# A change to a kernel

A Trainium2 kernel in Tile for eight cores. Each change is traced through the code before it is run; then its result is given, and at the end why.

## The inputs

From the reference program:

~~~python
kernel_name = 'mk_metaformer_d1_conv_nhwc512_r4_652646'
~~~

The reference program's inputs, by name, type and shape, before any split over the cores:

~~~text
x: bfloat16 [1, 32, 128, 128]
L0_conv_z2: bfloat16 [1, 32, 128, 128]
L0_conv_z3: bfloat16 [1, 32, 128, 128]
L0_conv_ln1_w: bfloat16 [32]
L0_conv_ln1_b: bfloat16 [32]
L0_conv_ln2_w: bfloat16 [32]
L0_conv_ln2_b: bfloat16 [32]
L0_conv_ln3_w: bfloat16 [32]
L0_conv_ln3_b: bfloat16 [32]
L0_conv_ln5_w: bfloat16 [32]
L0_conv_ln5_b: bfloat16 [32]
L0_conv_l1_w: bfloat16 [32, 32]
L0_conv_l1_b: bfloat16 [32]
L0_conv_l2_w: bfloat16 [32, 32]
L0_conv_l2_b: bfloat16 [32]
L0_conv_l3_w: bfloat16 [32, 32]
L0_conv_l3_b: bfloat16 [32]
L0_conv_l4_w: bfloat16 [32, 32]
L0_conv_l4_b: bfloat16 [32]
L0_conv_l5_w: bfloat16 [32, 32]
L0_conv_l5_b: bfloat16 [32]
L0_conv_g1_w: bfloat16 [32, 32]
L0_conv_g1_b: bfloat16 [32]
L0_conv_g2_w: bfloat16 [32, 32]
L0_conv_g2_b: bfloat16 [32]
L0_conv_g3_w: bfloat16 [32, 32]
L0_conv_g3_b: bfloat16 [32]
L0_conv_g4_w: bfloat16 [32, 32]
L0_conv_g4_b: bfloat16 [32]
L0_conv_g5_w: bfloat16 [32, 32]
L0_conv_g5_b: bfloat16 [32]
L0_ffn_W_g: bfloat16 [128, 8]
L0_ffn_w1: bfloat16 [8, 128, 512]
L0_ffn_b1: bfloat16 [8, 512]
L0_ffn_w2: bfloat16 [8, 512, 128]
L0_ffn_b2: bfloat16 [8, 128]
~~~

## The kernel

This version passes the check below.

~~~python
import itertools
from concourse import mybir
A = mybir.ActivationFunctionType
PARITY = sum((bin(x).count("1") & 1) << (31 - x) for x in range(32))
I32 = mybir.dt.int32
OP = mybir.AluOpType
BF = mybir.dt.bfloat16
F32 = mybir.dt.float32
AX = mybir.AxisListType
G8 = [list(range(8))]
ROWS = ("core_a", "core_b", "hbm")
PROJ = ["l3", "g3", "l4", "g4", "l1", "g1", "l2", "g2", "g5"]
NORM = [("ln2", 0, 2), ("ln3", 2, 4), ("ln1", 4, 9)]
def input_shard_spec():
    s = (None, None, ROWS, None)
    return {"x": s, "L0_conv_z2": s, "L0_conv_z3": s}
def kernel(tc, ins, outs):
    nc = tc.nc
    V, S, T, P = nc.vector, nc.scalar, nc.tensor, nc.gpsimd
    ins = {k: v[:] for k, v in ins.items()}
    C = {k[len("L0_conv_"):]: v for k, v in ins.items() if k.startswith("L0_conv_")}
    out = outs[0][:]
    def f2(ap):
        return ap.rearrange("p a b -> p (a b)")
    with tc.sbuf_pool(name="sb", bufs=1) as sb, tc.manual_schedule():
        def tl(name, shape, dt=BF):
            return sb.tile(shape, dt, name=name)
        raw = {k: tl("raw_" + k, [128, 4, 128]) for k in ("x", "z2", "z3")}
        wr_ = tl("wraw", [33, 9, 32])
        lnw = tl("lnw", [32, 3])
        lnb = tl("lnb", [32, 3])
        gb = tl("gb", [128, 1])
        w5r = tl("w5r", [128, 4, 32])
        ln5w = tl("ln5w", [128, 4])
        w5 = tl("w5", [32, 32])
        ln5b = tl("ln5b", [32, 1])
        wg = tl("wg", [128, 8])
        b2 = tl("b2", [16, 128])
        b2d = tl("b2d", [16, 2, 128])
        w1r = tl("w1r", [128, 8, 512])
        w1 = tl("w1", [128, 8, 512])
        w2 = tl("w2", [128, 8, 4, 128])
        XT = [2, 1, 1]
        xs = [tl("xs%d" % k, [128, 8, 16, XT[k], 4]) for k in range(3)]
        xr = [tl("xr%d" % k, [128, 8, 16, XT[k], 4]) for k in range(3)]
        zs = tl("zs", [128, 4, 128])
        zr = tl("zr", [128, 4, 128])
        ob = [tl("ob%d" % g, [128, 128]) for g in range(4)]
        full = [tl("full%d" % k, [128, 8, 2, 128]) for k in range(2)]
        S.preload_act_table_set("natural_log_exp_and_others")
        def load(k, src):
            nc.sync.dma_start(out=f2(raw[k][:]), in_=src.rearrange("o c (a g) j -> a (o c) (g j)", a=4))
        def loadw(m):
            nc.sync.dma_start(out=wr_[0:32, m, :], in_=C[PROJ[m] + "_w"])
        def loadb(m, eng=P):
            eng.dma_start(out=wr_[32:33, m, :], in_=C[PROJ[m] + "_b"].unsqueeze(0))
        load("x", ins["x"])
        load("z2", C["z2"])
        load("z3", C["z3"])
        for m in (1, 0):
            loadw(m)
            loadb(m, nc.sync)
        for m in (3, 2):
            loadw(m)
            loadb(m, nc.sync)
        for m in (5, 4, 7, 6):
            loadw(m)
        loadb(7, nc.sync)
        loadw(8)
        loadb(8, nc.sync)
        w1v = ins["L0_ffn_w1"].rearrange("e h f -> h e f")
        nc.sync.dma_start(out=w1r[:, 0:2], in_=w1v[:, 0:2])
        nc.sync.dma_start(out=w1[127:128], in_=ins["L0_ffn_b1"].unsqueeze(0))
        nc.sync.dma_start(out=w1r[:, 2:4], in_=w1v[:, 2:4])
        nc.sync.dma_start(out=w5[:], in_=C["l5_w"])
        nc.sync.dma_start(out=ln5b[:], in_=C["ln5_b"].unsqueeze(1))
        nc.sync.dma_start(out=w1r[:, 4:8], in_=w1v[:, 4:8])
        nc.sync.dma_start(out=wg[:], in_=ins["L0_ffn_W_g"])
        nc.sync.dma_start(out=b2[:], in_=ins["L0_ffn_b2"].unsqueeze(0).broadcast_to([2, 8, 128]))
        pi = tl("pi", [128, 32], I32)
        ci = tl("ci", [128, 32], I32)
        qi = tl("qi", [128, 16], I32)
        par = tl("par", [128, 32], I32)
        P.iota(pi[:], pattern=[[0, 32]], base=0, channel_multiplier=1)
        P.iota(ci[:], pattern=[[1, 32]], base=0, channel_multiplier=0)
        P.iota(par[:], pattern=[[0, 32]], base=PARITY, channel_multiplier=0)
        P.iota(qi[:], pattern=[[-8, 16]], base=0, channel_multiplier=1)
        cw = tl("cw", [33, 3, 4, 32])
        for q, n in enumerate(["ln2", "ln3", "ln1"]):
            P.dma_start(out=lnw[:, q:q + 1], in_=C[n + "_w"].unsqueeze(1))
        for q, n in enumerate(["ln2", "ln3", "ln1"]):
            P.dma_start(out=lnb[:, q:q + 1], in_=C[n + "_b"].unsqueeze(1))
        ones = tl("ones", [128, 128])
        V.memset(ones[:], 1.0)
        junk = tl("junk", [128, 512])
        V.memset(junk[:], 0.0)
        uni = tl("uni", [128, 4, 32])
        V.memset(uni[:], 0.0)
        V.memset(uni[:, :, 0:1], 1.0 / 128)
        p1 = pi[:, 0:1]
        hv = tl("hv", [128, 32], I32)
        pm_ = tl("pm_", [128, 4], I32)
        V.tensor_tensor(hv[:], pi[:], ci[:], OP.bitwise_and)
        V.tensor_scalar(pm_[:, 0:1], p1, 5, None, OP.logical_shift_right)
        V.tensor_tensor(hv[:], par[:], hv[:], OP.logical_shift_left)
        bd4 = tl("bd4", [128, 4])
        V.tensor_tensor(bd4[:], ci[:, 0:4], pm_[:, 0:1].broadcast_to([128, 4]), OP.is_equal)
        V.tensor_scalar(hv[:], hv[:], -2147483648, 0x3F800000, OP.bitwise_and, OP.bitwise_or)
        had = hv[:].bitcast(F32)
        bd1 = tl("bd1", [128, 4, 32])
        V.tensor_copy(bd1[:], bd4[:].unsqueeze(2).broadcast_to([128, 4, 32]))
        hbd = tl("hbd", [128, 4, 32])
        V.tensor_mul(hbd[:], had.unsqueeze(1).broadcast_to([128, 4, 32]), bd1[:])
        V.memset(hbd[:, :, 0:1], 0.0)
        e0 = tl("e0", [128, 2, 16])
        V.tensor_scalar(e0[:, 0], qi[:], 0.0, None, OP.is_equal)
        V.tensor_scalar(e0[:, 1], qi[:], 7.0, None, OP.is_equal)
        ev = tl("ev", [128, 1], F32)
        no0 = tl("no0", [128, 1], F32)
        b4 = tl("b4", [128, 4, 8])
        hs = tl("hs", [32, 32])
        eps = tl("eps", [128, 2], F32)
        V.memset(eps[:, 0:1], 1e-5)
        V.memset(eps[:, 1:2], 1e-6)
        e5, e6 = eps[:, 0:1], eps[:, 1:2]
        selt = tl("selt", [128, 4, 128])
        seltv = selt[:].rearrange("p g (a c) -> p (g a) c", c=32)
        S.mul(cw[32:33], uni[32:33].unsqueeze(1).broadcast_to([1, 3, 4, 32]), 128.0)
        S.copy(seltv, e0[:, 0].unsqueeze(2).broadcast_to([128, 16, 32]))
        S.copy(seltv[:, :, 0], e0[:, 1])
        mi = tl("mi", [128, 16], F32)
        mip = tl("mip", [128, 4, 4])
        mi32 = tl("mi32", [128, 8, 16])
        m128 = mi32[:].rearrange("p r i -> p (r i)")
        bd = tl("bd", [128, 9, 4, 32])
        t1 = tl("t1", [128, 512])
        loadb(5)
        ident = tl("ident", [128, 128])
        xm1 = tl("xm1", [128, 512], F32)
        sel5 = tl("sel5", [16, 4, 4, 32])
        cp = tl("cp", [128, 1], F32)
        k5 = tl("k5", [128, 4, 16, 32])
        wgc = tl("wgc", [128, 8])
        g5 = tl("g5", [128, 512], F32)
        cg = tl("cg", [128, 512], F32)
        x1 = tl("x1", [128, 4, 128], F32)
        tn = tl("tn", [128, 4, 128])
        st = tl("st2", [128, 4, 6], F32)
        mv = tl("mv2", [128, 4, 2], F32)
        rx = tl("rx2", [128, 4], F32)
        def f4(ap):
            return ap.rearrange("p r i t c -> p r (i t c)")
        def f3(ap):
            return ap.rearrange("p r g j -> p r (g j)")
        cc_ = tc.collective(replica_groups=G8, sems=8,
                            shared_outs=[f4(xr[0][:]), f4(xr[1][:]), f4(xr[2][:]), f2(zr[:]), f3(full[0][:]), f3(full[1][:])])
        with cc_ as cc:
          with tc.psum_pool(name="ps1", bufs=1) as ps, tc.sbuf_pool(name="wk", bufs=1) as wk:
            def bank(name, b=None):
                if b is None:
                    return ps.tile([128, 512], F32, name=name, tag="t%d" % next(rot), bufs=1)
                return ps.tile([128, 512], F32, name=name, tag="t%d" % b, bufs=1)
            rot = itertools.cycle(range(7))
            pj = ps.tile([128, 512], F32, name="pj", tag="j", bufs=1)
            def warm(k, n=512):
                for q in range(k):
                    T.matmul(pj[:, 0:n], ones[:], junk[:, 0:n], start=True, stop=True)
            warm(2)
            dd = [bank("d%d" % k, k) for k in (1, 2, 3)]
            def unit(k):
                for q in range(k):
                    T.matmul(dd[q][:], f2(uni[:]), ones[:].unsqueeze(1).broadcast_to([128, 4, 128]), start=True, stop=False)
            def centre(src, n, b, k=1):
                d = dd[b - 1]
                for g in range(k):
                    w = 512 // k
                    T.matmul(d[:, w * g:w * g + w], f2(hbd[:]), f2(src[:])[:, w * g:w * g + w], start=False, stop=(g == k - 1))
                dt = wk.tile([128, 4, 128], BF, name="dt_" + n)
                S.copy(f2(dt[:]), d[:])
                if n == "z3":
                    sq = wk.tile([128, 4, 128], BF, name="sq_" + n)
                    S.activation(f2(sq[:]), d[:], A.Square)
                    return dt, sq
                return dt
            def square(dt, n):
                sq = wk.tile([128, 4, 128], BF, name="sq_" + n)
                V.tensor_mul(f2(sq[:]), f2(dt[:]), f2(dt[:]))
                return sq
            def var(sqs, n, b):
                k = len(sqs)
                v = bank("v_" + n, b)
                for q, sq in enumerate(sqs):
                    for g in range(4):
                        T.matmul(v[32 * g:32 * g + 32, 128 * q:128 * q + 128], f2(b4[:]), sq[:, g, :], start=(q == 0),
                                 stop=(q == k - 1), tile_position=(0, 32 * g))
                ln = wk.tile([128, k, 128], F32, name="ln_" + n)
                S.activation(f2(ln[:]), v[:, 0:128 * k], A.Ln, bias=ev[:])
                rs = wk.tile([128, k, 128], BF, name="rs_" + n)
                S.activation(f2(rs[:]), f2(ln[:]), A.Exp, scale=-0.5)
                return rs
            def select(rs, n, b):
                r = bank("r_" + n, b)
                for g in range(4):
                    T.matmul(r[:, 128 * g:128 * g + 128], selt[:, g, :], rs[:], start=(g == 0), stop=(g == 3))
                return r
            def scale(d, r, n):
                a = wk.tile([128, 4, 128], BF, name="a_" + n)
                V.tensor_mul(f2(a[:]), f2(d[:]), r[:])
                return a
            def foldmm(a, b, k):
                pw = bank("pw%d" % a, k)
                pwv = pw[:, 0:32 * (b - a)].rearrange("p (m c) -> p m c", c=32)
                todo = [(q, max(a, lo), min(b, hi)) for q, (n, lo, hi) in enumerate(NORM) if max(a, lo) < min(b, hi)]
                for q, l, h in todo:
                    T.matmul(pwv[:, l - a:h - a], f2(cw[:, q]), wr_[:, l:h, :], start=(l == a), stop=(h == b))
                return pwv
            def fold(a, b, pwv, eng=V):
                eng.tensor_mul(bd[:, a:b], pwv.unsqueeze(2).broadcast_to([128, b - a, 4, 32]),
                             bd1[:].unsqueeze(1).broadcast_to([128, b - a, 4, 32]))
            xt = raw["x"]
            st0 = wk.tile([128, 4, 6], F32, name="st")
            mv0 = wk.tile([128, 4, 2], F32, name="mv")
            for g in range(4):
                V.bn_stats(st0[:, g, :], xt[:, g, :])
            for g in range(4):
                V.bn_aggr(mv0[:, g, :], st0[:, g, :])
            V.tensor_scalar(hs[:], hbd[0:32, 0], 1.0 / 32, None, OP.mult)
            V.tensor_scalar(pm_[:, 1:2], p1, 31, None, OP.bitwise_and)
            V.tensor_scalar(pm_[:, 2:3], p1, 7, None, OP.bitwise_and)
            V.tensor_scalar(no0[:], pm_[:, 1:2], 0.0, 1.0 / 1024, OP.not_equal, OP.mult)
            V.tensor_scalar(ev[:], pm_[:, 2:3], 7.0, 1e-5, OP.is_equal, OP.max)
            V.tensor_scalar(b4[:], bd1[:, :, 0:8], no0[:], None, OP.mult)
            V.memset(b4[:, :, 7:8], 0.0)
            P.tensor_mul(cw[0:32], hs[:].unsqueeze(1).unsqueeze(1).broadcast_to([32, 3, 4, 32]),
                         lnw[:].unsqueeze(2).unsqueeze(3).broadcast_to([32, 3, 4, 32]))
            P.tensor_copy(cw[0:32, :, :, 0], lnb[:].unsqueeze(2).broadcast_to([32, 3, 4]))
            loadb(4)
            loadb(6)
            P.dma_start(out=w5r[:], in_=C["l5_w"].rearrange("(r a) d -> r a d", a=4).unsqueeze(1).broadcast_to([8, 16, 4, 32]))
            P.dma_start(out=ln5w[:], in_=C["ln5_w"].rearrange("(r a) -> r a", a=4).unsqueeze(1).broadcast_to([8, 16, 4]))
            P.dma_start(out=gb[:], in_=C["l5_b"].unsqueeze(0).unsqueeze(2).broadcast_to([4, 32, 1]))
            P.affine_select(out=ident[:], in_=ones[:], pattern=[[-1, 128]], compare_op=OP.is_equal,
                            fill=0.0, base=0, channel_multiplier=1)
            drop = tl("drop", [128, 128])
            P.affine_select(out=drop[:], in_=ident[:], pattern=[[0, 128]], compare_op=OP.not_equal,
                            fill=-1.0, base=-127, channel_multiplier=1)
            P.memset(drop[:, 127:128], 0.0)
            lx0 = wk.tile([128, 4], F32, name="lx")
            S.activation(lx0[:], mv0[:, :, 1], A.Ln, bias=e6)
            rx0 = wk.tile([128, 4], F32, name="rx")
            S.activation(rx0[:], lx0[:], A.Exp, scale=-0.5)
            unit(3)
            d2 = centre(raw["z2"], "z2", 1)
            d3, s3 = centre(raw["z3"], "z3", 2)
            warm(2)
            xn = wk.tile([128, 4, 128], BF, name="xn")
            for g in range(4):
                V.tensor_scalar(xn[:, g, :], xt[:, g, :], mv0[:, g, 0:1], rx0[:, g:g + 1], OP.subtract, OP.mult)
            s2 = square(d2, "z2")
            dx = centre(xn, "x", 3, 4)
            warm(2)
            rs = var([s2, s3], "z", 4)
            V.tensor_scalar(pm_[:, 3:4], p1, 15, None, OP.bitwise_and)
            V.tensor_tensor(mi[:], ci[:, 0:16], pm_[:, 3:4].broadcast_to([128, 16]), OP.is_equal)
            V.tensor_copy(mip[:], mi[:].rearrange("p (a g) -> p g a", g=4))
            sx = square(dx, "x")
            pwa = foldmm(0, 2, 6)
            fold(0, 2, pwa)
            warm(2)
            rsx = var([sx], "x", 5)
            pwc = foldmm(2, 4, 3)
            fold(2, 4, pwc)
            a2 = scale(d2, select(rs[:, 0], "z2", 0), "z2")
            r_3 = select(rs[:, 1], "z3", 1)
            r_x = select(rsx[:, 0], "x", 2)
            S.preload_act_table_set("exp_and_others")
            def main(a, m, b):
                dst = bank("pr%d" % m, b)
                for g in range(4):
                    o = dst[:].rearrange("p (s i g c) -> p g i s c", s=8, i=4, g=4)[:, g]
                    T.matmul(o, a[:, g, :], bd[:, m].rearrange("p i c -> p (i c)"), start=(g == 0), stop=(g == 3))
                return dst
            def gate(dst, lin, g, name):
                th = wk.tile([128, 512], F32, name="th_" + name)
                S.activation(th[:], g[:], A.Tanh, scale=0.5)
                V.scalar_tensor_tensor(dst.rearrange("p s i c -> p (s i) c"), th[:].rearrange("p (x c) -> p x c", c=4), 1.0,
                                       lin[:].rearrange("p (x c) -> p x c", c=4), OP.add, OP.mult)
            def send(k):
                inc = cc.remote_dma_broadcast_einops(f4(xr[k][:]), f4(xs[k][:]), remote_sem=cc.sems[k],
                                                     rearrange="R p S f -> S p R f")
                cc.wait_inc(cc.sems[k], inc, acquire=[f4(xr[k][:])])
            bk = {}
            pwb = foldmm(4, 6, 6)
            fold(4, 6, pwb)
            warm(1)
            bk[1] = main(a2, 1, 3)
            bk[0] = main(a2, 0, 4)
            ax = scale(dx, r_x, "x")
            a3 = scale(d3, r_3, "z3")
            pwd = foldmm(6, 8, 5)
            bk[5] = main(ax, 5, 6)
            bk[4] = main(ax, 4, 2)
            gate(xs[0][:, :, :, 0, :], bk[0], bk[1], "p2")
            pws = wk.tile([128, 2, 32], BF, name="pws")
            S.copy(pws[:], pwd)
            fold(6, 8, pws[:], P)
            pwe = foldmm(8, 9, 5)
            gate(xs[1][:, :, :, 0, :], bk[4], bk[5], "z12")
            pwt = wk.tile([128, 1, 32], BF, name="pwt")
            S.copy(pwt[:], pwe)
            fold(8, 9, pwt[:], P)
            P.tensor_mul(w5r[:], w5r[:], ln5w[:].unsqueeze(2).broadcast_to([128, 4, 32]))
            wc = tl("wc", [32, 4, 32])
            P.tensor_copy(wc[:], w5[:].unsqueeze(1).broadcast_to([32, 4, 32]))
            P.tensor_scalar(mi32[:], mi[:].unsqueeze(1).broadcast_to([128, 8, 16]), 1.0 / 32, None, OP.mult)
            send(1)
            bk[3] = main(a3, 3, 0)
            bk[2] = main(a3, 2, 1)
            gate(xs[0][:, :, :, 1, :], bk[2], bk[3], "p3")
            send(0)
            bk[7] = main(ax, 7, 3)
            bk[6] = main(ax, 6, 4)
            def k5slab(eng, a):
                eng.tensor_mul(k5[:, a], w5r[:, a].unsqueeze(1).broadcast_to([128, 16, 32]),
                               mip[:].rearrange("p g a -> p (g a)").unsqueeze(2).broadcast_to([128, 16, 32]))
            gate(xs[2][:, :, :, 0, :], bk[6], bk[7], "z13")
            send(2)
            pg = bank("pg", 6)
            T.matmul(pg[:], bd[:, 8].rearrange("p i c -> p (i c)"), f2(ax[:]), start=True, stop=True)
            S.activation(g5[:], pg[:], A.Tanh, scale=0.5)
            S.preload_act_table_set("natural_log_exp_and_others")
            pq = bank("pq")
            for a in range(4):
                T.matmul(pq[:, 0:32], m128, w5r[:, a, :], start=(a == 0), stop=(a == 3))
            V.tensor_sub(w5r[:], w5r[:], pq[:, 0:32].unsqueeze(1).broadcast_to([128, 4, 32]))
            P.tensor_scalar(sel5[:].rearrange("p g a c -> p (g a) c"),
                            mip[0:16].rearrange("p g a -> p (g a)").unsqueeze(2).broadcast_to([16, 16, 32]), 0.5, None, OP.mult)
            k5slab(P, 0)
            k5slab(P, 1)
            def prep(e, eng=S):
                pf = bank("pf")
                T.matmul(pf[:], drop[:], w1r[:, e, :], start=True, stop=True)
                if eng is V:
                    V.tensor_copy(w1[0:127, e], pf[0:127])
                else:
                    S.copy(w1[0:127, e], pf[0:127])
            def zc(t, k, c):
                return t[:, :, :, k, c].rearrange("p r i -> p (r i)")
            zt = wk.tile([128, 4, 128], BF, name="zt")
            for h in range(2):
                ptr = bank("ptr")
                for c in range(2):
                    T.matmul(ptr[:, 128 * c:128 * c + 128], zc(xr[1], 0, 2 * h + c), ident[:], start=(c == 0), stop=(c == 1))
                (V.tensor_copy, S.copy)[h](f2(zt[:, 2 * h:2 * h + 2]), ptr[:, 0:256])
            pk = bank("pk")
            T.matmul(pk[:, 0:1], f2(wc[:]), ln5b[:], start=True, stop=True)
            V.tensor_scalar(cp[:], pk[:, 0:1], gb[:], 0.5, OP.add, OP.mult)
            prep(0)
            pz = [bank("pz%d" % h) for h in range(2)]
            for h in range(2):
                for c in range(2):
                    T.matmul(pz[h][:, 128 * c:128 * c + 128], zc(xr[0], 0, 2 * h + c), zt[:, 2 * h + c, :],
                             start=(c == 0), stop=False)
            for h in range(2):
                for c in range(2):
                    T.matmul(pz[h][:, 128 * c:128 * c + 128], zc(xr[2], 0, 2 * h + c), zc(xr[0], 1, 2 * h + c),
                             start=False, stop=(c == 1))
            V.tensor_scalar(f2(zs[:, 0:2]), pz[0][:, 0:256], 0.25, None, OP.mult)
            S.activation(f2(zs[:, 2:4]), pz[1][:, 0:256], A.Copy, scale=0.25)
            prep(1)
            prep(2)
            prep(3)
            prep(4)
            inc = cc.remote_dma_broadcast_einops(f2(zr[:]), f2(zs[:]), remote_sem=cc.sems[3],
                                                 rearrange="R (S a) f -> S (R a) f")
            m8 = tl("m8", [16, 2], F32)
            P.affine_select(out=m8[:], in_=ones[0:16, 0:2], pattern=[[-8, 2]], compare_op=OP.is_ge, fill=0.0, base=0,
                            channel_multiplier=1)
            P.affine_select(out=m8[:], in_=m8[:], pattern=[[8, 2]], compare_op=OP.is_ge, fill=0.0, base=7,
                            channel_multiplier=-1)
            P.memset(t1[:], 1.0)
            P.tensor_mul(b2d[:], b2[:].unsqueeze(1).broadcast_to([16, 2, 128]), m8[:].unsqueeze(2).broadcast_to([16, 2, 128]))
            P.memset(w2[0:1, 0, 0, 0:1], 0.0)
            P.memset(w2[0:1, 4, 0, 0:1], 0.0)
            w2v = ins["L0_ffn_w2"].rearrange("e (p c) h -> p e c h", c=4)
            nc.sync.dma_start(out=w2[:, 0:4], in_=w2v[:, 0:4])
            nc.sync.dma_start(out=w2[:, 4:8], in_=w2v[:, 4:8])
            P.tensor_scalar(xm1[:], f2(raw["x"][:]), -1.0, None, OP.add)
            cc.wait_inc(cc.sems[3], inc, acquire=[f2(zr[:])])
            k5slab(V, 2)
            k5slab(V, 3)
            warm(2)
            pm = bank("pm")
            for c in range(4):
                T.matmul(pm[:, 0:128], m128, zr[:, c, :], start=(c == 0), stop=(c == 3))
            p5 = bank("p5")
            for g in range(4):
                for c in range(4):
                    T.matmul(p5[:, 128 * g:128 * g + 128], k5[:, c, 4 * g:4 * g + 4, :].rearrange("p i c -> p (i c)"),
                             zr[:, c, :], start=(c == 0 and g == 0), stop=(c == 3 and g == 3))
            d5 = wk.tile([128, 4, 128], BF, name="d5")
            sq5 = wk.tile([128, 4, 128], BF, name="sq5")
            for h in range(2):
                V.tensor_sub(d5[:, 2 * h:2 * h + 2], zr[:, 2 * h:2 * h + 2], pm[:, 0:128].unsqueeze(1).broadcast_to([128, 2, 128]))
                if h == 0:
                    S.activation(sq5[:, 0:2], d5[:, 0:2], A.Square)
                else:
                    V.tensor_mul(sq5[:, 2:4], d5[:, 2:4], d5[:, 2:4])
            pv = bank("pv")
            for c in range(4):
                T.matmul(pv[:, 0:128], m128, sq5[:, c, :], start=(c == 0), stop=(c == 3))
            qq = wk.tile([128, 512], F32, name="qq")
            V.scalar_tensor_tensor(qq[:], g5[:], 1.0, p5[:], OP.add, OP.mult)
            V.tensor_scalar(cg[:], g5[:], 1.0, cp[:], OP.add, OP.mult)
            l5 = wk.tile([128, 128], F32, name="l5")
            S.activation(l5[0:16], pv[0:16, 0:128], A.Ln, bias=eps[0:16, 0:1])
            r5 = wk.tile([16, 128], BF, name="r5")
            S.activation(r5[:], l5[0:16], A.Exp, scale=-0.5)
            prep(5)
            prep(6)
            pr = [bank("pr%d" % k) for k in range(2)]
            for g in range(4):
                T.matmul(pr[g > 0][:, 128 * g:128 * g + 128], sel5[:, g].rearrange("p a c -> p (a c)"), r5[:],
                         start=(g < 2), stop=(g in (0, 3)))
            zz = tl("zz", [128, 512], F32)
            ez = tl("ez", [128, 512], F32)
            u = tl("u", [128, 512], F32)
            H = [slice(0, 128), slice(128, 256), slice(256, 512)]
            h0, h1, h2 = H
            lx = wk.tile([128, 1], F32, name="lx2")
            x1f = f2(x1[:])
            def u_(h):
                V.scalar_tensor_tensor(u[:, h], zz[:, h], 0.0, xm1[:, h], OP.max, OP.add)
            def x1_(h):
                V.scalar_tensor_tensor(x1f[:, h], ez[:, h], 1.0, u[:, h], OP.min, OP.add)
            def warmat(k):
                V.memset(junk[:, 0:2], 0.0)
                warm(k)
            def zz_(h):
                V.tensor_mul(zz[:, h], qq[:, h], pr[h.start > 0][:, h])
            def cg_(h):
                V.tensor_add(zz[:, h], zz[:, h], cg[:, h])
            def ez_(h):
                S.activation(ez[:, h], zz[:, h], A.Exp)
            def stat(g):
                V.bn_stats(st[:, g, :], x1[:, g, :])
            def aggr(g):
                V.bn_aggr(mv[:, g, :], st[:, g, :])
            zz_(h0)
            zz_(h1)
            cg_(h0)
            ez_(h0)
            zz_(h2)
            u_(h0)
            pwg = bank("pwg")
            T.matmul(pwg[:, 0:8], drop[:], wg[:], start=True, stop=True)
            prep(7)
            warm(9)
            x1_(h0)
            cg_(h1)
            ez_(h1)
            stat(0)
            cg_(h2)
            aggr(0)
            S.activation(lx[:], mv[:, 0:1, 1], A.Ln, bias=e5)
            ez_(h2)
            S.activation(rx[:, 0:1], lx[:], A.Exp, scale=-0.5)
            u_(h1)
            x1_(h1)
            S.preload_act_table_set("gelu_and_others")
            V.tensor_scalar(tn[:, 0, :], x1[:, 0, :], mv[:, 0, 0:1], rx[:, 0:1], OP.subtract, OP.mult)
            V.tensor_copy(wgc[:], pwg[:, 0:8])
            stat(1)
            aggr(1)
          vb = tl("vb", [128, 4], F32)
          yb = tl("yb", [128, 4], F32)
          tb = tl("tb", [128, 4], F32)
          acc = tl("acc", [128, 4, 128], F32)
          wr = tl("wr", [128, 4, 8], F32)
          with tc.psum_pool(name="ps3", bufs=1, reuse_waits="tile") as ps, tc.sbuf_pool(name="wk3", bufs=1) as wk:
            def dn(name):
                return ps.tile([128, 4, 128], F32, name=name, tag="dn", bufs=3)
            def misc(name):
                return ps.tile([128, 4, 128], F32, name=name, tag="misc", bufs=1)
            def tokens(gs):
                n = len(gs)
                pt = misc("pt")
                for q, g in enumerate(gs):
                    T.matmul(pt[:, q, :], tn[:, g, :], ident[:], start=(q == 0), stop=(q == n - 1))
                V.tensor_copy(t1[0:127, 128 * gs[0]:128 * (gs[0] + n)], f2(pt[0:127, 0:n, :]))
            wb = wk.tile([128, 4, 8], BF, name="wb")
            P.memset(wb[:], 0.0)
            def router(gs):
                k, n = gs[0], len(gs)
                G = slice(k, k + n)
                W = [128, n, 8]
                def t(name, sh=W):
                    return wk.tile(sh, F32, name=name + str(k))
                pl = misc("pl")
                for q, g in enumerate(gs):
                    T.matmul(pl[:, 0, 8 * q:8 * q + 8], t1[:, 128 * g:128 * g + 128], wgc[:], start=(q == 0), stop=(q == n - 1))
                mx, sh, th, mk, den, ex, sm = t("mx"), t("sh"), t("th"), t("mk"), t("den"), t("ex"), t("sm", [128, n])
                lg = pl[:, 0, 0:8 * n].rearrange("p (g e) -> p g e", g=n)
                for q in range(n):
                    V.max(mx[:, q, :], lg[:, q, :])
                yield
                V.tensor_sub(sh[:], lg, mx[:, :, 0:1].broadcast_to(W))
                yield
                S.activation(th[:], sh[:], A.Tanh, scale=0.5)
                V.tensor_tensor(mk[:], lg, mx[:, :, 1:2].broadcast_to(W), OP.is_ge)
                yield
                V.tensor_scalar(den[:], th[:], -1.0, 1.0, OP.mult, OP.add)
                yield
                V.reciprocal(den[:], den[:])
                yield
                V.scalar_tensor_tensor(ex[:], th[:], 1.0, den[:], OP.add, OP.mult)
                yield
                V.reduce_sum(sm[:], ex[:], axis=AX.X)
                V.tensor_mul(ex[:], ex[:], mk[:])
                yield
                V.reciprocal(sm[:], sm[:])
                yield
                V.tensor_mul(wr[:, G], ex[:], sm[:].unsqueeze(2).broadcast_to(W))
                yield
                V.tensor_copy(wb[:, G], wr[:, G])
            def stats(gs, h, eng):
                G = slice(gs[0], gs[0] + len(gs))
                if h:
                    u_(h)
                    yield
                    x1_(h)
                    yield
                    for g in gs:
                        stat(g)
                        yield
                    for g in gs:
                        aggr(g)
                    yield
                V.tensor_scalar(vb[:, G], mv[:, G, 1], 1e-5, None, OP.add)
                yield
                V.tensor_scalar(tb[:, G].bitcast(I32), vb[:, G].bitcast(I32), 1, None, OP.logical_shift_right)
                yield
                V.tensor_scalar(yb[:, G].bitcast(I32), tb[:, G].bitcast(I32), -1, 0x5F3759DF, OP.mult, OP.add)
                yield
                for q in range(2):
                    eng.tensor_mul(tb[:, G], yb[:, G], yb[:, G])
                    yield
                    eng.tensor_mul(tb[:, G], tb[:, G], vb[:, G])
                    yield
                    eng.tensor_scalar(tb[:, G], tb[:, G], -0.5, 1.5, OP.mult, OP.add)
                    yield
                    eng.tensor_mul(rx[:, G] if q == 1 else yb[:, G], tb[:, G], yb[:, G])
                    yield
                for g in gs:
                    V.tensor_scalar(tn[:, g, :], x1[:, g, :], mv[:, g, 0:1], rx[:, g:g + 1], OP.subtract, OP.mult)
                yield
            def run(first, other):
                for q in first:
                    next(other, None)
            def b2t(gs):
                m = 8 * len(gs)
                pt = misc("pwt")
                T.matmul(pt[0:m, 0, :], f2(wb[:, gs[0]:gs[-1] + 1]), ident[:], start=True, stop=True)
                wt = wk.tile([m, 128], BF, name="wt%d" % gs[0])
                V.tensor_copy(wt[:], pt[0:m, 0, :])
                return wt
            def b2part(gs, wt):
                k, m, n = gs[0], 8 * len(gs), len(gs)
                G = slice(gs[0], gs[-1] + 1)
                pb = misc("pb")
                T.matmul(f2(pb[:, 0:n]), wt[:], f2(b2d[:]) if n == 2 else b2[0:8], start=True, stop=True)
                V.tensor_add(acc[:, G] if k > 1 else ob[k][:].unsqueeze(1), acc[:, G], pb[:, 0:n])
            def up(gs, e):
                n = 128 * len(gs)
                hh = wk.tile([128, 4, n], BF, name="hh", tag="hh%d" % len(gs), bufs=5)
                fs = 512 // n
                for h in range(4 // fs):
                    pu = ps.tile([128, fs, n], F32, name="pu", tag="up", bufs=4)
                    for f in range(fs):
                        T.matmul(pu[:, f, :], w1[:, e].rearrange("p (f c) -> p c f", c=4)[:, fs * h + f],
                                 t1[:, 128 * gs[0]:128 * gs[0] + n], start=(f == 0), stop=(f == fs - 1))
                    S.activation(hh[:, fs * h:fs * h + fs], pu[:], A.Gelu)
                return hh
            quad = []
            def down(gs, e, hh):
                four = len(gs) == 1 and gs[0] < 2
                if not four or not quad:
                    quad[:] = [(dn("pd"), e)]
                pd, e0 = quad[0]
                q0 = e - e0
                last = not four or q0 == 3
                for q, g in enumerate(gs):
                    for f in range(4):
                        T.matmul(pd[:, q0 + q, :], hh[:, f, 128 * q:128 * q + 128], w2[:, e, f, :],
                                 start=(f == 0 and q == 0 and q0 == 0), stop=(f == 3 and g == gs[-1] and last))
                if not last:
                    return
                quad.clear()
                full_banks.append((gs, e0, e, pd))
                if not four:
                    flush()
            full_banks = []
            def flush(fill=iter(())):
                gs, e0, e, pd = full_banks.pop(0)
                for k in range(e0, e + 1):
                    for q, g in enumerate(gs):
                        V.scalar_tensor_tensor(ob[g][:] if k == 7 and g > 1 else acc[:, g, :], pd[:, k - e0 + q, :],
                                               wr[:, g, k:k + 1], (acc if k else x1)[:, g, :], OP.mult, OP.add)
                        next(fill, None)
            def gather(sem, dst, src):
                inc = cc.remote_dma_broadcast_einops(dst, src, remote_sem=cc.sems[sem], repeat="R p f -> S p R f")
                cc.wait_inc(cc.sems[sem], inc, acquire=[dst])
            def store(k):
                ov = out.rearrange("o c (r a q g) j -> q a (o c) r (g j)", r=8, a=4, q=2)[k]
                for a in range(4):
                    (nc.sync, P)[a % 2].dma_start(out=ov[a], in_=f3(full[k][32 * a:32 * a + 32]))
            seq = [((g,), e) for g in (0, 1) for e in range(8)] + [((2, 3), e) for e in range(6)]
            seq += [((2,), 6), ((2,), 7), ((3,), 6), ((3,), 7)]
            tokens((0,))
            s1, s2 = stats((1,), None, V), stats((2, 3), h2, P)
            ra = router((0,))
            next(ra)
            next(s1)
            hs = [up(*seq[0])]
            next(ra)
            next(s1)
            next(ra)
            next(s1)
            hs += [up(*seq[1]), up(*seq[2])]
            for q in range(4):
                next(s1)
            s2a = itertools.islice(s2, 18)
            for q, _ in enumerate(ra):
                next(s1, None)
                if q % 2:
                    next(s2a)
            rb = router((1,))
            rc = router((2, 3))
            steps = {0: [(s1, 99)], 5: [(s2a, 99)], 8: [(rb, 13)], 10: [(s2, 99)], 16: [(rc, 13)]}
            nxt = 3
            late = {13: [(0,)], 17: [(1,)], 18: [(2, 3)]}
            for n, (gs, e) in enumerate(seq):
                while nxt < min(n + 4, len(seq)) and n >= {8: 6, 16: 12}.get(nxt, 0):
                    hs.append(up(*seq[nxt]))
                    nxt += 1
                if n == 5:
                    tokens((1,))
                    flush(s2a)
                    next(rb)
                if n == 8:
                    flush(rb)
                if n == 11:
                    tokens((2, 3))
                    next(rc)
                if n == 12:
                    flush(rc)
                if n == 16:
                    flush(rc)
                down(gs, e, hs[n])
                for gen, k in steps.get(n, ()):
                    for q in range(k):
                        if next(gen, gen) is gen:
                            break
                for q in late.get(n, ()):
                    b2part(q, b2t(q))
                    if q[0] < 2:
                        gather(4 + q[0], full[0][:, :, q[0], :], ob[q[0]][:])
                        if q[0]:
                            store(0)
                if e == 7 and gs[0] > 1:
                    for g in gs:
                        gather(4 + g, full[g // 2][:, :, g % 2, :], ob[g][:])
                    if gs[-1] % 2:
                        store(1)
~~~

## The check

Each version is built for the chip and then run in the instruction-level simulator with its race detector on. The run must end, and the outputs must be finite and agree with the reference within bounds. A version can fail by a data race, a semaphore race, a deadlock, NaN or inf, wrong values, a read of memory that it has not written, or a refusal by the build. The simulator fills memory that was never written with NaN and refuses most reads of bytes that still belong to an earlier tile. Tile gives a tile its slot at its first write; tiles of one tag take their slots in the order in which the code first writes them, while other ready work may be reordered; a deadlock over slots is found when the kernel is built.

## Change 1, to the kernel above

~~~diff
--- before.py
+++ after.py
@@ -629,18 +629,18 @@
             hs += [up(*seq[1]), up(*seq[2])]
             for q in range(4):
                 next(s1)
-            s2a = itertools.islice(s2, 18)
+            s2a = itertools.islice(s2, 16)
             for q, _ in enumerate(ra):
                 next(s1, None)
                 if q % 2:
                     next(s2a)
             rb = router((1,))
             rc = router((2, 3))
-            steps = {0: [(s1, 99)], 5: [(s2a, 99)], 8: [(rb, 13)], 10: [(s2, 99)], 16: [(rc, 13)]}
+            steps = {0: [(s1, 99)], 5: [(s2a, 99)], 9: [(s2, 99), (rb, 13)], 15: [(rc, 13)]}
             nxt = 3
             late = {13: [(0,)], 17: [(1,)], 18: [(2, 3)]}
             for n, (gs, e) in enumerate(seq):
-                while nxt < min(n + 4, len(seq)) and n >= {8: 6, 16: 12}.get(nxt, 0):
+                while nxt < min(n + 4, len(seq)) and n >= {8: 6, 16: 13}.get(nxt, 0):
                     hs.append(up(*seq[nxt]))
                     nxt += 1
                 if n == 5:
@@ -649,13 +649,15 @@
                     next(rb)
                 if n == 8:
                     flush(rb)
-                if n == 11:
+                if n == 12:
                     tokens((2, 3))
+                    flush(rb)
                     next(rc)
-                if n == 12:
-                    flush(rc)
+                if n == 15:
+                    for q in range(4):
+                        next(rc)
                 if n == 16:
-                    flush(rc)
+                    flush()
                 down(gs, e, hs[n])
                 for gen, k in steps.get(n, ()):
                     for q in range(k):
~~~

### Trace

1. The diff, hunk by hunk.
 - `islice(s2, 18)` becomes 16: this moves the cut in the stats generator of groups 2 and 3 (`tn`, `rx`).
 - `steps`: the tail of `rb` moves from n=8 to n=9, the tail of `s2` from n=10 to n=9, and the tail of `rc` from n=16 to n=15.
 - The gate for `up` number 16 moves from n>=12 to n>=13 (tags `hh2`, `up`).
 - `tokens((2, 3))` and `next(rc)` move from n=11 to n=12 (tag `misc`), and the flush at n=12 is filled by `rb` instead of `rc`.
 - A new block at n=15 takes four steps of `rc`. The flush at n=16 loses its filler.

2. The `islice` cut. `stats((2, 3), h2, P)` yields after `u_`, `x1_`, two `stat`, the two `aggr` together, `vb`, `tb`, `yb`, then 2 × 4 Newton steps, then the two `tn` writes. That is 5 + 3 + 8 + 1 = 17 yields. A cut at 16 stops after `rx[:, G]` is written and leaves the `tn` writes.
 - `ra` has 9 yields, three of them already taken, so its loop runs for q = 0..5. The bare `next(s2a)` fires at q = 1, 3, 5: three steps, with no early exhaustion.
 - The flush at n=5 takes four more, and `5: [(s2a, 99)]` takes the rest up to 16.
 - At n=9 `(s2, 99)` resumes the underlying generator and emits the writes to `tn[:, 2]` and `tn[:, 3]`.
 - The first reader is `tokens((2, 3))`, now at n=12, so the order is right.

3. `rb`. `next(rb)` at n=5 is step 1 (the matmuls into `pl` and `V.max`). `flush(rb)` at n=8 gives steps 2 to 5, so both reads of `lg` (the `tensor_sub` and the `is_ge`) are emitted there. The n=9 entry finishes it, writing `wr[:, 1]` and `wb[:, 1]`.
 - The first reader of `wr[:, 1]` outside `rb` is the flush of `((1,), 0, 3, pd)` at n=12.
 - There `flush(rb)` calls `next(fill, None)` on an exhausted generator, which is harmless. It also means that the four fill slots of n=12 no longer advance `rc`.

4. The `up` gate. At n=12, `nxt` = 16 < min(16, 20) is false already. At n=13, 16 < 17 holds and 13 >= 13, so `up((2, 3), 0)` is emitted, after `tokens((2, 3))` wrote `t1[0:127, 256:512]` at n=12. `hs[16]` exists by n=16. No more than four `hh1` tiles are pending against `bufs=5`. This does no harm.

5. The flushes. Quads end at n = 3, 7, 11 and 15, and the flushes are at n = 5, 8, 12 and 16, unchanged in count. `flush()` at n=16 uses the default empty iterator and pops `((1,), 4, 7, pd)` before `down` for n=16 appends its own entry. `rc` is finished at n=15, so `wr[:, 2:4]` is written before the flush inside `down` at n=16 reads it. `wb[:, 2:4]` is written before `b2t((2, 3))` at n=18.

6. The tag `misc`: `ps.tile([128, 4, 128], F32, name=name, tag="misc", bufs=1)`, a single slot. Which tiles take it from n=12 on, in the order of their first write?
 - n=12, `tokens((2, 3))`: `pt`, matmul then `V.tensor_copy` into `t1`, finished in place.
 - n=12, `next(rc)`: `pl` of groups (2, 3), matmuls, then `V.max(mx[:, q, :], lg[:, q, :])` for q = 0, 1, then the generator stops at its first yield.
 - n=13, `late = {13: [(0,)], ...}`: `b2t((0,))` takes `misc("pwt")` and its matmul writes it; then `b2part` takes `misc("pb")`.
 - n=15, the new block: steps 2 to 5 of `rc`.

 Does `pl` still have readers after n=13? Step 2 is `V.tensor_sub(sh[:], lg, mx[:, :, 0:1]...)` and step 3 is `V.tensor_tensor(mk[:], lg, ...)`. Both read `pl` through `lg`, and both are emitted at n=15. In the code before the change, `next(rc)` at n=11 and four steps of `flush(rc)` at n=12 put both reads ahead of n=13.

7. Following that overlap. The slot of `pl` is released only after all its accessors, including the two at n=15. `pwt` gets the slot at its first write, `T.matmul(pt[0:m, 0, :], f2(wb[...]), ident[:], ...)` at n=13. So that matmul waits for the VectorE `tensor_sub` and `is_ge` of n=15.
 - The VectorE order in the code is: n=13 `V.tensor_copy(wt[:], pt[0:m, 0, :])`, then `V.tensor_add(ob[0]...)`, then at n=15 the `tensor_sub`.
 - `V.tensor_copy(wt...)` waits for the `pwt` matmul.
 - The Trainium skill states that VectorE's queue is strict FIFO, so the `tensor_sub` cannot pass the copy once both are queued in this order.
 - The cycle is: `pwt` matmul → `tensor_sub` on `pl` → (queue order) `tensor_copy` of `wt` → `pwt` matmul.

8. Could another order break the cycle? The `tensor_sub` depends only on `pl` and `mx`, both ready after n=12, so a scheduler free to lift it over the copy would escape. The kernel opens `tc.manual_schedule()`, which points to instructions keeping the order of the code on each engine. How strictly it does so is not in the printed lines. A second slot for `misc` would also break it, but `bufs=1` is explicit, and `reuse_waits="tile"` does not add one.

9. The same test on the other `misc` tiles. `pl` of group 1 is last read at n=8, before `tokens` at n=12. `pwt` and `pb` at n=17 and n=18 come after `rc` has ended at n=15. Only the n=13 pair overlaps.

10. Weighing. The generator counts, the moved `tn` writes and the flush order all hold. The fault is the single `misc` slot: `pl` of groups (2, 3) stays alive from n=12 to n=15 while `pwt` and `pb` want its place at n=13, and VectorE's later reads of `pl` stand behind a copy that needs `pwt`. With the order of the code kept, this is certain and would be found as a slot deadlock when the kernel is built. The forecast is a deadlock; the remaining doubt is whether the reads could be lifted ahead.

Verdict before the run: it deadlocks (chance of passing: 8 in 100).

### Result

The version deadlocked.

~~~text
concourse.bass_interp.DeadlockException: Deadlock detected!
Tile pwt_898 (needed by I-899, InstMatmult from kernel.py::563) is waiting for a slot of tag 'misc' of pool 'ps3' (bufs=1); all of that tag's slots are held by pl_868.
If the tiles on a line above must be live at the same time, raise bufs= for their tag or give some of them another tag.
Core 0, ins I-901, InstTensorCopy from kernel.py::565 deadlocked waiting for instruction I-899, InstMatmult from kernel.py::563 to complete in instruction I-901
Core 0, ins I-903, InstMatmult from kernel.py::571 deadlocked waiting for instruction I-901, InstTensorCopy from kernel.py::565 to complete in instruction I-903
Core 0, ins I-903, InstMatmult from kernel.py::571 deadlocked waiting for instruction I-899, InstMatmult from kernel.py::563 to start in instruction I-903
Core 0, ins I-904, InstTensorTensor from kernel.py::572 deadlocked waiting for instruction I-903, InstMatmult from kernel.py::571 to complete in instruction I-904
Core 0, ins I-904, InstTensorTensor from kernel.py::572 deadlocked waiting for instruction I-899, InstMatmult from kernel.py::563 to start in instruction I-904
Core 0, ins I-904, InstTensorTensor from kernel.py::572 deadlocked waiting for instruction I-901, InstTensorCopy from kernel.py::565 to start in instruction I-904
Core 0, ins I-905, InstRemoteDMABroadcastHostgenTriggerAnt from kernel.py::611 deadlocked waiting for instruction I-904, InstTensorTensor from kernel.py::572 to complete in instruction I-905
Core 0, ins I-906, InstRemoteWaitInc from kernel.py::612 deadlocked waiting for instruction I-905, InstRemoteDMABroadcastHostgenTriggerAnt from kernel.py::611 to complete in instruction I-906
Core 0, ins I-909, InstMatmult from kernel.py::580 deadlocked waiting for instruction I-903, InstMatmult from kernel.py::571 to start in instruction I-909
Core 0, ins I-910, InstMatmult from kernel.py::58
~~~

## Trying a fix

Step 7 found it, over the tiles of step 6: `pl_868` is the router tile of groups (2, 3), `pwt_898` the `b2t((0,))` tile at n=13, I-899 its matmul and I-901 the copy into `wt`. Both reads of `lg` must precede that copy.

~~~diff
--- before.py
+++ after.py
@@ -653,5 +653,6 @@
                     tokens((2, 3))
                     flush(rb)
-                    next(rc)
+                    for q in range(3):
+                        next(rc)
                 if n == 15:
                     for q in range(4):
~~~

Three steps of `rc` at n=12 emit `V.max`, the `tensor_sub` and the `is_ge`, so `pl` has no reader left when `pwt` asks for the slot at n=13. The four steps at n=15 bring the count to seven of nine yields, so no bare `next` runs out, and the entry for 15 ends the generator. The order of flushes and gathers stays. The small risk is a second fault that the deadlock hid. Chance of passing: 91 in 100.

The patched version passed the check.

The run confirms that the slot wait is gone and that no second fault stood behind it in the simulator; the patched version was not run on a chip. The patch cures the fault for the check. It gives up part of the change: both reads of `pl` return to n=12, while all the later steps of `rc` stay at n=15. By the code, `late` could instead take `(0,)` at n=15, after those steps; that was not run.

## Why change 1 failed

The deciding rule is that a one-slot tag passes to its next tile only after every access to the tile that holds it. It comes from the code's `bufs=1` and the message; the order of the code, kept on VectorE, whose queue the Trainium skill states is strict FIFO, closes the cycle. The original kernel was protected by `flush(rc)` at n=12, which emitted both readers of `pl` before n=13.

On a chip. The build stops while the instructions are being ordered, so no program exists and nothing reaches a chip.

The trace in hindsight. The forecast was right, and by the real cause: steps 6 and 7 hold, and the message names the same two tiles.

Step 4 is false in one number: "min(16, 20)". `seq` has 8 + 8 + 6 + 4 = 26 entries, so it is min(16, 26); the value 16 and the conclusion stand. Step 1 is also false on `s2`: by step 2's own count of 17 yields, the old cut at 18 drained the generator at n=5, so nothing was left at n=10, and the `tn` writes move from n=5 to n=9. The verdict does not turn on it.

Step 8 left open how strictly `tc.manual_schedule()` keeps the order, which the printed lines do not show. The result settles it for this build: I-904 waits for I-901 to start, and `pl_868` still holds the slot, so its last reader was not lifted ahead. Its remark on `reuse_waits="tile"` was a guess, borne out by the message's "bufs=1". The trace named no second fault, and the pass of the patched version shows none for the check.

To carry over. When a change splits or moves the steps of a generator that holds a tile of a one-slot tag, list every first write to that tag between the tile's first write and its last access. A cycle closes when that last access stands, by the order of an engine or by a dependency, behind such a write or behind anything that waits for it; here it was the copy that reads `pwt`.
